# A change to a kernel

A Trainium2 kernel in raw Bass. Each change is traced through the code before it is run; then its result is given, and at the end why.

## The inputs

The reference program's inputs, by name, type and shape:

~~~text
x: float32 [6250, 64]
src: int32 [200000]
dst: int32 [200000]
edge_attr_16: float32 [200000, 16]
edge_weight: float32 [200000]
edge_weight_n2: float32 [200000]
L0_gnn_W1n: float32 [64, 128]
L0_gnn_b1n: float32 [128]
L0_gnn_W1r: float32 [64, 128]
L0_gnn_Wl1: float32 [64, 128]
L0_gnn_bl1: float32 [128]
L0_gnn_W2n: float32 [128, 64]
L0_gnn_b2n: float32 [64]
L0_gnn_W2r: float32 [128, 64]
L0_gnn_Wl2: float32 [128, 64]
L0_gnn_bl2: float32 [64]
L2_gnn_W: float32 [64, 64]
L2_gnn_b: float32 [64]
L2_gnn_deg_coeff: float32 [2]
L2_gnn_coeff_param: float32 [3]
L2_gnn_scale_param: float32 [1]
L3_gnn_W: float32 [64, 64]
L3_gnn_w_att: float32 [1, 144]
L3_gnn_bias: float32 [64]
~~~

## The kernel

This version passes the check below. Parts that the changes do not touch are left out, as marked.

~~~python
from contextlib import ExitStack
import numpy as np
import concourse.bass as bass
from concourse import mybir
F32 = mybir.dt.float32
I32 = mybir.dt.int32
BF16 = mybir.dt.bfloat16
ALU = mybir.AluOpType
ACT = mybir.ActivationFunctionType
AX = mybir.AxisListType.X
P = 128
N = 6250
E = 200000
D = 64
NB = 49
# ... lines 16 to 22 left out
W = 66
# ... lines 24 to 34 left out
FORCE = 0.0
class Sem:
    def __init__(self, at, o=0):
        self.at, self.o, self.n = at, o, 0
    def by(self, ins, k=1):
        ins.then_inc(self.at, k)
        self.n += k
        return ins
def gnn_kernel(nc, x, src, dst, eattr, ew, ew2, W1n, b1n, W1r, Wl1, bl1, W2n, b2n, W2r, Wl2, bl2,
               W2g, b2g, dcoef, cpar, spar, W3, watt, bias3, out):
    with ExitStack() as ctx:
        def sb(name, shape, dt=F32):
            return ctx.enter_context(nc.sbuf_tensor(name, shape, dt))
        def sem(name):
            return Sem(ctx.enter_context(nc.semaphore(name)))
# ... lines 50 to 59 left out
        AD = dram("AD", (NB, P, NB * P), BF16)
# ... lines 61 to 68 left out
        U = sb("U", [P, 20800])
        EDG = sb("EDG", [P, 6 * C])
# ... lines 71 to 73 left out
        X = sb("X", [P, NB, D])
        A = sb("A", [P, NB, W])
        T = sb("T", [P, NB, W])
        MISC = sb("MISC", [P, 13 * P])
        trilo, triup, triin, onesf, Wst, W2c, wtmp, small, small2 = (MISC[:, P * n:P * n + P] for n in range(9))
        catT, hT = (MISC[:, P * n:P * n + 2 * P].rearrange("p (a f) -> p a f", a=2) for n in (9, 11))
        ident = sb("ident", [P, P])
# ... lines 81 to 94 left out
        sc = sb("sc", [P, 48])
        deg = sb("deg", [P, NB])
        rdeg = sb("rdeg", [P, NB])
        dis = sb("dis", [P, NB])
        nod = sb("nod", [P, 8, NB])
        flag = sb("flag", [1, 4], I32)
        edge = sb("edge", [P, 8, NB])
        ps = [ctx.enter_context(nc.psum_tensor(f"ps{i}", [P, 512], F32)) for i in range(8)]
# ... lines 103 to 112 left out
        def part(start, n):
            assert start + n <= 20800
            return U[:, start:start + n]
        def on(s, o):
            return Sem(s.at, o)
        dv, ac = sem("dve_step"), sem("act_step")
# ... lines 119 to 375 left out
        o2 = 1280
        LT = [t.bitcast(BF16) for t in (part(o2, 180), part(o2 + 180, 180), EDG[:, 9180:9360])]
        NL = len(LT)
        L_ = [l[:, 0:4 * CP].rearrange("p (f c k) -> p f c k", f=2, k=2) for l in LT]
        LF = [l[:, 4 * CP:2 * NF * CP].rearrange("p (c f k) -> p c f k", f=8, k=2) for l in LT]
        o2 += 360
        OH = [part(o2 + 882 * i, 882).bitcast(BF16).rearrange("p (c i k) -> p c i k", c=CP, k=2) for i in range(2)]
        o2 += 1764
        HC = CP // 2
# ... lines 385 to 391 stand in the diff
        XW = 3 * D + 1
        Xs = EDG[:, 0:4729].bitcast(BF16)[:, 0:NB * XW].rearrange("p (b f) -> p b f", f=XW)
        Xs3 = Xs[:, :, 0:3 * D].rearrange("p b (s f) -> p b s f", s=3)
        NHB = 3
        NH7, GH = 7, 7 * P
        HOT = [EDG[:, 4730 + 896 * i:4730 + 896 * i + 896].bitcast(BF16).rearrange("p (s c r) -> p s c r", s=2, r=P) for i in range(NHB)]
        OS, OD = ([h[:, s, :, :] for h in HOT] for s in range(2))
        rst = [EDG[:, 7802 + P * i:7802 + P * i + P].bitcast(BF16) for i in range(2)]
        RK = EDG[:, 8058:8940].bitcast(BF16).rearrange("p (j c k) -> p j c k", j=NB, k=2)
        shim = EDG[:, 8940:8958].bitcast(BF16).rearrange("p (c k) -> p c k", k=2)
        sdb = [EDG[:, 8958 + 98 * i:9056 + 98 * i].bitcast(BF16).rearrange("p (b s c) -> p b s c", b=NH7, s=2) for i in range(2)]
# ... lines 403 to 413 left out
        rec_t, rec_ev = sem("rec_turned"), sem("rec_evac")
        src_hot, off_mm, off_ev, run_mm = sem("src_hot"), sem("off_mm"), sem("off_evac"), sem("run_mm")
        rank_ok, fld_hot, slot_mm, slot_ev, slot_ea = sem("rank_ok"), sem("field_hot"), sem("slot_mm"), sem("slot_evac"), sem("slot_evac_act")
# ... lines 417 to 419 left out
        hid, relu, outp, t_out, x_in = sem("hidden"), sem("relu"), sem("layer_out"), sem("t_out"), sem("x_in")
        row_t, row_ev = sem("rows_t"), sem("rows_ev")
        x_ok = on(spl_a, 2)
        xadd = [part(o2 + 6272 + D * i, D) for i in range(2)]
        over_in, over_t, bounds_t = sem("over_in"), sem("over_t"), sem("bounds_t")
        root_in, root_out = sem("root_in"), sem("root_out")
# ... lines 426 to 431 stand in the diff
            for k in range(NB * NH7):
                i, b, r = k // NH7, k % NH7, k % NHB
# ... lines 434 to 439 stand in the diff
            def biased(i):
                pool.wait_ge(t_out.at, i + 1)
                x_in.by(pool.tensor_tensor(X[:, i, :], X[:, i, :], xadd[i % 2], ALU.add))
                pool.wait_ge(x_in.at, i + 1)
# ... lines 444 to 456 left out
        def pairs_act(act):
            def node_terms():
                act.wait_ge(ld_x.at, 32)
                spl_a.by(act.activation(Xs3[:, :, 0, :], X[:, :, :], ACT.Copy))
                act.wait_ge(spl_d.at, 1)
                spl_a.by(act.activation(Xs3[:, :, 1, :], A[:, :, 0:D], ACT.Copy))
# ... lines 463 to 469 left out
            def dense(i, n):
# ... lines 471 to 493 left out
                elif n == 11:
                    act.wait_ge(row_t.at, i + 1)
# ... lines 496 to 498 left out
                elif n == 12:
                    act.wait_ge(row_ev.at, i + 1)
# ... lines 501 to 503 left out
            def count(i, n):
# ... lines 505 to 507 left out
                if n == 0 and i >= NPW:
                    act.wait_ge(ad_st[i % NPW].at, 16 * (i // NPW))
# ... lines 510 to 515 left out
            for t in range(LAST):
# ... lines 517 to 530 left out
                if e is not None:
                    act.wait_ge(slot_mm.at, 2 * e + 2)
                    if e >= 2:
                        act.wait_ge(hot8.at, NH7 * (e - 1))
# ... lines 535 to 537 left out
                    slot_ea.by(act.activation(E3[:, e, 2:4, :].rearrange("p f j -> p (f j)"), ps[3][:, 2 * NB:4 * NB], ACT.Copy))
# ... lines 539 to 556 left out
                if i is not None:
                    count(i, 5)
                if d is not None:
                    dense(d, 9)
                if i is not None:
# ... lines 562 to 567 stand in the diff
                act.wait_ge(rw_st[r].at, rw_st[r].n)
            act.wait_ge(root_in.at, 1)
            root_out.by(act.activation(nod[:, 0, :], nod[:, 1, :], ACT.Sqrt))
        def pairs_pe(pe):
            def records(j):
                pe.wait_ge(rc_ld[j % 2].at, 16 * (j // 2 + 1))
                if j:
                    pe.wait_ge(rec_ev.at, j)
# ... lines 576 to 579 left out
            def offsets(j):
                pe.wait_ge(src_hot.at, j + 1)
                pe.wait_ge(rec_ev.at, j + 1)
# ... lines 583 to 621 left out
            def count(i, n):
                g, m = groups[n]
                gg = i * NG4 + n
                pe.wait_ge(hot8.at, NH7 * i + (g + m - 1) // 7 + 1)
# ... lines 626 to 644 left out
            def dense(i, n):
                q = i % 2
                if n == 4:
                    pe.wait_ge(cat_d.at, i + 1)
                    pe.wait_ge(cat_x.at, i + 1)
                    pe.wait_ge(row_ev.at, i + 1)
                    cat_t.by(pe.transpose(ps[7][:, 0:P], cat[q], ident[:, :]))
                elif n == 6:
                    pe.wait_ge(cat_ev.at, i + 1)
                    hid.by(pe.matmul(ps[7][:, P:2 * P], Wst, catT[:, q, :], start=True, stop=True))
                elif n == 8:
                    pe.wait_ge(relu.at, i + 1)
                    outp.by(pe.matmul(ps[7][:, 2 * P:3 * P], hT[:, q, :], W2c, start=True, stop=True))
                elif n == 2:
                    if i:
                        pe.wait_ge(t_out.at, i)
                    pe.wait_ge(slot_ea.at, i + 1)
                    pe.transpose(ps[7][0:NB, 0:P], E3v[:, i, :, 0], ident[:, :])
                    row_t.by(pe.transpose(ps[7][0:NB, P:2 * P], E3v[:, i, :, 1], ident[:, :]))
            pe.wait_ge(const_b.at, 1)
# ... lines 665 to 670 stand in the diff
                    count(d, 9)
                    use(d, 8)
                if j is not None:
                    offsets(j)
                if d is not None:
# ... lines 676 to 722 left out
                    count(i, 7)
                    use(i, 6)
                if jb is not None:
                    slots(jb, 1, 0, 3)
                    slots(jb, 1, 3, 6)
# ... lines 728 to 736 stand in the diff
            dve.wait_ge(side_st.at, 64)
            def node_terms():
                dve.wait_ge(spl_a.at, 1)
                spl_d.by(dve.tensor_tensor(A[:, :, 0:D], X[:, :, :], Xs3[:, :, 0, :], ALU.subtract))
                spl_d.by(dve.memset(Xs[:, :, 3 * D:XW], 1.0))
                dve.wait_ge(spl_a.at, 2)
                dve.wait_ge(spl_d.at, 1)
                spl_d.by(dve.tensor_tensor(A[:, :, 0:D], A[:, :, 0:D], Xs3[:, :, 1, :], ALU.subtract))
                dve.wait_ge(spl_d.at, 3)
                spl_d.by(dve.tensor_copy(Xs3[:, :, 2, :], A[:, :, 0:D]))
            def own():
                dve.wait_ge(dv.at, dv.n)
            def sources(j):
                L, o_ = L_[j % NL], OH[j % 2]
                dve.wait_ge(rec_ev.at, j + 1)
                if j:
                    dve.wait_ge(src_hot.at, j)
                dv.by(dve.scalar_tensor_tensor(shim, L[:, 1, :, :], float(j), L[:, 0, :, :], ALU.is_equal, ALU.mult))
                own()
# ... lines 756 to 758 left out
                src_hot.by(dve.tensor_tensor(o_, bc(i2v.unsqueeze(1), [P, CP, NB, 2]), bc(shim.unsqueeze(2), [P, CP, NB, 2]), ALU.is_equal))
# ... lines 760 to 765 left out
            def rank_hots(j, h):
                k = 2 * j + h
                dve.wait_ge(rank_ok.at, k + 1)
                if k >= 2:
                    dve.wait_ge(slot_mm.at, k - 1)
                dv.by(dve.tensor_tensor(OHR[h], bc(r2v.unsqueeze(1), [P, HC, P, 2]),
                                        bc(RK[:, j, HC * h:HC * h + HC, :].unsqueeze(2), [P, HC, P, 2]), ALU.is_equal))
# ... lines 773 to 779 left out
            def hots(i, b):
                k = NH7 * i + b
                r = k % NHB
                dve.wait_ge(slot_ev.at, i + 1)
                if k >= NHB:
                    kk = k - NHB
                    dve.wait_ge(count4.at, NG4 * (kk // NH7) + (7 * (kk % NH7) + 6) // 4 + 1)
                    dve.wait_ge(hot_st[r].at, 32 * (k // NHB))
# ... lines 788 to 790 left out
            def dense(i, n):
                q = i % 2
                if n == 2:
                    dve.wait_ge(agg.at, i + 1)
                    dv.by(dve.tensor_reduce(A[:, i, 0:D], ps[6][:, 0:3 * D].rearrange("p (s f) -> p f s", f=D), AX, ALU.add))
                    dv.by(dve.tensor_copy(deg[:, i:i + 1], ps[6][:, 3 * D:XW]))
# ... lines 797 to 802 stand in the diff
                    node_terms()
                for n in range(NG4):
                    if j is not None:
                        if n == 0:
                            sources(j)
                        elif n in (4, 9):
                            ranks(j, (4, 9).index(n))
                    if jb is not None:
                        if n in (0, 5):
                            rank_hots(jb, (0, 5).index(n))
                        elif n in (1, 6):
                            fields(jb, (1, 6).index(n), 0, 5)
                        elif n in (3, 8):
                            fields(jb, (3, 8).index(n), 5, HC)
                    if d is not None:
# ... lines 818 to 834 stand in the diff
            dv.by(dve.tensor_tensor(dis[:, :], dis[:, :], nod[:, 5, :], ALU.mult))
            own()
        def normalise(dve, bl, step, root_i, root_o, done, scratch=None):
            x_, t_ = X[:, bl, :], T[:, bl, 0:D] if scratch is None else scratch
            dve.wait_ge(step.at, step.n)
            step.by(dve.tensor_reduce(nod[:, 0, bl], x_, AX, ALU.add))
# ... lines 841 to 843 left out
            step.by(dve.tensor_tensor(x_, x_, wide(nod[:, 0, :], bl), ALU.subtract))
            dve.wait_ge(step.at, step.n)
            step.by(dve.tensor_tensor(t_, x_, x_, ALU.mult))
            dve.wait_ge(step.at, step.n)
            step.by(dve.tensor_reduce(nod[:, 1, bl], t_, AX, ALU.add))
# ... lines 849 to 853 left out
            done.by(dve.tensor_tensor(x_, x_, wide(nod[:, 3, :], bl), ALU.mult))
            dve.wait_ge(done.at, done.n)
# ... lines 856 to 858 left out
        def attention_rows(dve, bl, step, done, scratch=None):
            g = [P, bl.stop - bl.start, D]
            s_ = A[:, bl, 0:D] if scratch is None else scratch
            step.by(dve.tensor_tensor(s_, T[:, bl, 0:D], bc(war[:, 80:144].unsqueeze(1), g), ALU.mult))
            dve.wait_ge(step.at, step.n)
            step.by(dve.tensor_reduce(T[:, bl, D], s_, AX, ALU.add))
            dve.wait_ge(step.at, step.n)
# ... lines 866 to 903 stand in the diff
            pool.wait_ge(msk_ld.at, msk_ld.o + 16)
            for g in range(NGB):
                bl = slice(GB * g, GB * g + GB)
                if g:
                    pool.wait_ge(msk_ok.at, msk_ok.o + 2 * g)
                    msk_d.by(pool.memset(mdif[:, :, 0:1], 1.0))
                    msk_d.by(pool.memset(mdif[:, :, P:P + 1], 1.0))
                msk_d.by(pool.tensor_tensor(mdif[:, :, 1:P], mdst[:, bl, 1:P], mdst[:, bl, 0:P - 1], ALU.subtract))
                pool.wait_ge(msk_d.at, msk_d.o + 4 * g + 3)
                msk_d.by(pool.tensor_scalar(mdif, mdif, 0.0, 1.0, ALU.is_equal, ALU.subtract))
                pool.wait_ge(msk_d.at, msk_d.o + 4 * g + 4)
                msk_ok.by(pool.tensor_scalar(mboth[:, bl, 0, :], mdif[:, :, 0:P], BIG, None, ALU.mult))
                msk_ok.by(pool.tensor_scalar(mboth[:, bl, 1, :], mdif[:, :, 1:P + 1], -1.0, None, ALU.mult))
            pool.wait_ge(msk_st.at, msk_st.o + 16 * NGB)
        def passes_sp(sp):
            msk_ld.by(sp.dma_start(mdst, ROWS3[1].rearrange("d (s r) -> s d r", r=P)), 16)
# ... lines 920 to 925 stand in the diff
                        msk_st.by(sp.dma_start(MSK[GB * g:GB * g + GB].rearrange("d s m r -> s d (m r)"),
                                               mboth[:, GB * g:GB * g + GB, :, :].rearrange("p d m r -> p d (m r)")), 16)
                    if i >= NA:
                        sp.wait_ge(row_mm.at, p * NB + i - NA + 1)
                    elif p:
                        sp.wait_ge(row_mm.at, last_row(r) + 1)
                    ar_ld[r].by(sp.dma_start(arow[r], AD[i]), 16)
        def project_pe(pe, b, wt, banks, done, sem_t, sem_ev, sem_mm, sem_out):
            h = len(banks) // 2
            pe.wait_ge(normed.at, done)
            if b >= h:
                pe.wait_ge(sem_ev.at, b - h + 1)
            sem_t.by(pe.transpose(ps[banks[b % h]][0:D, 0:P], X[:, b, :], ident[:, :]))
# ... lines 939 to 946 left out
        def project_act(act, b, banks, sem_t, sem_ev, sem_mm):
# ... lines 948 to 951 left out
            sem_ev.by(act.activation(catT[0:D, b % 2, :], ps[banks[b % h]][0:D, 0:P], ACT.Copy))
        def passes_pe(pe):
            def due(i):
                g, b = due_steps(i)
                if g is not None:
# ... lines 957 to 979 stand in the diff
                due(i)
            project_mm(pe, NB - 1, Wg, (0, 1, 2, 3), pj_ev, pj_mm, pj_out)
        def passes_act(act):
            def due(i):
                g, b = due_steps(i)
                if g is not None:
                    norms(g - 1)
                if b is not None:
                    project_act(act, b, (0, 1, 2, 3), pj_t, pj_ev, pj_mm)
            def norms(g):
                bl = slice(GB * g, GB * g + GB)
                act.wait_ge(nr_i.at, g + 1)
                nr_o.by(act.activation(nod[:, 4, bl], nod[:, 1, bl], ACT.Sqrt))
                act.wait_ge(inv_ok.at, inv_ok.o + g + 1)
                act.wait_ge(ws_i.at, 2 * g + 1)
# ... lines 995 to 1006 stand in the diff
                act.wait_ge(xs_i.at, 2 * g + 1)
                cs_a.by(act.activation(XsB[:, bl, 0, :], T[:, bl, 0:D], ACT.Copy))
                act.wait_ge(xs_i.at, 2 * g + 2)
                cs_a.by(act.activation(XsB[:, bl, 1, :], A[:, bl, 0:D], ACT.Copy))
            for i in range(NB):
                due(i)
                if i % GB == GB - 1:
                    square_root(act, slice(i - GB + 1, i + 1), ln_i, ln_o)
            for i in range(NB, NB + GB):
                due(i)
            norms(NGB - 1)
        def passes_dve(dve):
            def due(i):
                g, b = due_steps(i)
                if g is not None:
                    lift(g * GB - 1)
                    norms(g - 1)
                if b is not None and b % GB:
                    lift(b - 1)
            def lift(b):
                dve.wait_ge(pj_mm.at, b + 1)
                pj_out.by(dve.tensor_tensor(T[:, b, 0:D], ps[2 + b % 2][:, 0:D], brow[:, 1, :], ALU.add))
            def norms(g):
                bl = slice(GB * g, GB * g + GB)
                dve.wait_ge(pj_out.at, pj_out.n)
                dvf.by(dve.tensor_tensor(A[:, bl, 0:D], T[:, bl, 0:D], T[:, bl, 0:D], ALU.mult))
                dve.wait_ge(dvf.at, dvf.n)
                dvf.by(dve.tensor_reduce(nod[:, 1, bl], A[:, bl, 0:D], AX, ALU.add))
                dve.wait_ge(dvf.at, dvf.n)
                nr_i.by(dve.tensor_scalar(nod[:, 1, bl], nod[:, 1, bl], TINY, None, ALU.max))
                ws_i.by(dve.scalar_tensor_tensor(X[:, bl, :], T[:, bl, 0:D], sc[:, 18:19], X[:, bl, :], ALU.mult, ALU.add))
                dve.wait_ge(nr_o.at, g + 1)
                inv_ok.by(dve.reciprocal(T[:, bl, D], nod[:, 4, bl]))
                dve.wait_ge(inv_ok.at, inv_ok.o + g + 1)
                dve.wait_ge(cs_a.at, NGB + 2 * NGB + 2 * g + 1)
                ws_i.by(dve.tensor_tensor(A[:, bl, 0:65], T[:, bl, 0:65], Ws[:, bl, 0, 0:65], ALU.subtract))
                dve.wait_ge(cs_a.at, NGB + 2 * NGB + 2 * g + 2)
# ... lines 1044 to 1058 stand in the diff
                    row_red.by(dve.tensor_reduce(A[:, i, 0:D], ps[4 + i % 4][:, 0:192].rearrange("p (s f) -> p f s", f=D), AX, ALU.add))
                    if p:
                        due(i)
                    if i % GB < GB - 1:
                        continue
                    g, bl = i // GB, slice(i - GB + 1, i + 1)
                    a_, x_ = A[:, bl, 0:D], X[:, bl, :]
                    dve.wait_ge(row_red.at, row_red.n)
                    dvf.by(dve.tensor_tensor(a_, a_, wide((dis if p else rdeg)[:, :], bl), ALU.mult))
                    dve.wait_ge(dvf.at, dvf.n)
                    dvf.by(dve.tensor_tensor(x_, x_, a_, ALU.add))
                    normalise(dve, bl, dvf, ln_i, ln_o, normed)
                    if p:
                        continue
                    xs_i.by(dve.tensor_tensor(T[:, bl, 0:D], x_, wide(dis[:, :], bl), ALU.mult))
                    dve.wait_ge(cs_a.at, NGB + 2 * g + 1)
                    xs_i.by(dve.tensor_tensor(a_, T[:, bl, 0:D], XsB[:, bl, 0, :], ALU.subtract))
                    dve.wait_ge(cs_a.at, NGB + 2 * g + 2)
                    dvf.by(dve.tensor_tensor(a_, a_, XsB[:, bl, 1, :], ALU.subtract))
                    dve.wait_ge(dvf.at, dvf.n)
                    xs_o.by(dve.tensor_copy(XsB[:, bl, 2, :], a_))
            for i in range(NB, NB + GB):
                due(i)
            lift(NB - 1)
            norms(NGB - 1)
            dve.wait_ge(ws_o.at, NGB)
# ... lines 1085 to 1087 left out
        NR = 6
# ... lines 1089 to 1107 left out
        rows_ld = [sem(f"rows_ld{i}") for i in range(NR)]
# ... lines 1109 to 1111 left out
        os_ld = [sem(f"os_ld{i}") for i in range(4)]
# ... lines 1113 to 1131 left out
        def pairs3_sp(sp):
            def columns(n):
                r, c0 = n % NR, G * n
                if n >= NR:
                    sp.wait_ge(r_got.at, n - NR + 1)
                rows_ld[r].by(sp.dma_start(rw[r], ROWS[c0:c0 + G, :, :].rearrange("c f r -> (c f r)").partition_broadcast(P)), 16)
            def hots(m):
                if m >= 4:
                    sp.wait_ge(os_ld[m % 4].at, 16 * (m // 4))
# ... lines 1141 to 1143 left out
            sp.wait_ge(row_mm.at, 2 * NB)
            sp.wait_ge(msk_st.at, msk_st.o + 16 * NGB)
# ... lines 1146 to 1178 left out
        def pairs3_pe(pe):
# ... lines 1180 to 1199 left out
            def spread(m):
# ... lines 1201 to 1203 left out
                pe.wait_ge(os_ld[m % 4].at, 16 * (m // 4 + 1))
# ... lines 1205 to 1209 left out
            pe.wait_ge(ws_o.at, NGB)
# ... lines 1211 to 1221 left out
        def pairs3_act(act):
            def columns(n):
                if n % 3 == 0:
                    r = n % NR
                    act.wait_ge(rows_ld[r].at, 16 * (n // NR + 1))
                    ac.by(act.activation(rw[r], rw[r], ACT.Abs, bias=negp[:, 0:1]))
                    act.wait_ge(ac.at, ac.n)
                    hot_a.by(act.activation(rw[r], rw[r], ACT.Relu, bias=1.0, scale=-1.0))
# ... lines 1230 to 1268 left out
        def pairs3_dve(dve):
            def columns(n):
                if n % 3:
                    r = n % NR
                    dve.wait_ge(rows_ld[r].at, 16 * (n // NR + 1))
                    hot_d.by(dve.tensor_scalar(rw[r], rw[r], iotap[:, 0:1], None, ALU.is_equal))
# ... lines 1275 to 1303 left out
            def normal(g, q):
                bl = slice(GB * g, GB * g + GB)
                x_, t_ = X[:, bl, :], T[:, bl, 0:D]
# ... lines 1307 to 1320 left out
                elif q == 7:
                    dve.wait_ge(ln_o.at, ln_i.n)
# ... lines 1323 to 1327 left out
            for n in range(NLAST):
# ... lines 1329 to 1345 left out
                if g is not None:
                    dve.wait_ge(p3_out.at, GB * g + GB)
                    dve.wait_ge(normed.at, normed.n)
                    attention_rows(dve, slice(GB * g, GB * g + GB), dvf, att, rows_s)
            dve.wait_ge(att.at, NGB)
# ... lines 1351 to 1380 left out
        masks = [MISC[0:NB, 1365 + P * i:1365 + P * i + P].bitcast(BF16).rearrange("p (m r) -> p m r", m=2) for i in range(2)]
        identh = ident[0:NB, 0:NB].bitcast(BF16).rearrange("p (r h) -> p r h", h=2)[:, :, 1]
# ... lines 1383 to 1396 left out
        pre_m, pre_w = on(summed, NB), on(agg, NB)
        ost, odt = on(c_got, NG), on(r_got, NG)
        hg, hev = on(r_used, NG), on(pj_t, NB)
        mk_ld = [on(ad_st[0], 16 * ((NB + 1) // 2)), on(ad_st[1], 16 * (NB // 2))]
        vop, rop = on(cat_t, NB), on(cat_ev, NB)
        zok, ztr, ylok, ytr = on(coef, NB), on(coll, NB), on(p3_t, NB), on(p3_ev, NB)
        ysok, ymm, miok, alg = on(p3_mm, NB), on(p3_out, NB), on(pj_ev, NB), on(pj_mm, NB)
        exi, exo = on(pj_out, NB), on(row_mm, 2 * NB)
        vok, rok = on(row_red, 2 * NB), on(ws_o, NGB)
        look, sprd, redd = on(nr_o, NGB), on(cs_d, NGB), on(xs_o, NGB)
# ... lines 1407 to 1414 stand in the diff
            return (k // G, k % G, k) if 0 <= k < NT else (None, None, None)
        GV, GR = (), ()
        def value_at(eng, k):
            d, g = k // G, k % G
            if g in GV:
                eng.wait_ge(vop.at, vop.o + d * len(GV) + GV.index(g) + 1)
            else:
                eng.wait_ge(vok.at, vok.o + d * (G - len(GV)) + sum(h not in GV for h in range(g + 1)))
        def rest_at(eng, k):
            d, g = k // G, k % G
            if g in GR:
                eng.wait_ge(rop.at, rop.o + d * len(GR) + GR.index(g) + 1)
            else:
                eng.wait_ge(rok.at, rok.o + d * (G - len(GR)) + sum(h not in GR for h in range(g + 1)))
# ... lines 1429 to 1431 left out
        def pairs4_sp(sp):
            def sources(u):
# ... lines 1434 to 1436 left out
                elif u == 4:
# ... lines 1438 to 1456 left out
            sp.wait_ge(att.at, NGB)
# ... lines 1458 to 1482 left out
        def seven(g):
            return slice(G * g, G * g + G)
# ... lines 1485 to 1585 left out
        def pairs4_dve(dve):
# ... lines 1587 to 1610 left out
            def targets(u):
                r, n = u % NRL, cells(u)
                dve.wait_ge(dlo_ld[r].at, dlo_ld[r].o + 16 * (u // NRL + 1))
                odt.by(dve.tensor_scalar(drow2[r][:, 0:n], drow2[r][:, 0:n], iotap[:, 0:1], None, ALU.is_equal))
            def own():
                dve.wait_ge(dvf.at, dvf.n)
            def last_norm(u):
# ... lines 1618 to 1622 left out
                a_, x_ = A[:, al, 0:D], X[:, bl, :]
# ... lines 1624 to 1655 left out
            for t in range(LASTT):
# ... lines 1657 to 1710 left out
                if d is not None:
                    dve.wait_ge(ymm.at, ymm.o + d + 1)
                    pm = ps[4][:, 0:4 * NB].rearrange("p (s f) -> p s f", f=4)
                    dvf.by(dve.tensor_reduce(sm4, pm[:, :, 0:3], AX, ALU.add))
                    dvf.by(dve.tensor_scalar(t4, pm[:, :, 3], BIG, -BIG, ALU.mult, ALU.add))
                    own()
                    dvf.by(dve.scalar_tensor_tensor(w4, sm4, RIf[:, d, 0:1], t4, ALU.add, ALU.add))
                    own()
                    dvf.by(dve.tensor_reduce(m4[:, 1:2], w4, AX, ALU.max))
                    own()
                    dvf.by(dve.tensor_scalar(RIf[:, d, 3:4], m4[:, 1:2], 0.2, m4[:, 1:2], ALU.mult, ALU.max))
                    dvf.by(dve.tensor_scalar(top, m4[:, 1:2], 0.2, m4[:, 1:2], ALU.mult, ALU.max))
                    own()
                    dvf.by(dve.tensor_tensor(RIf[:, d, 4:5], top, RI[:, d, 3:4], ALU.subtract))
                    dvf.by(dve.tensor_tensor(rest, top, RI[:, d, 3:4], ALU.subtract))
                    own()
                    miok.by(dve.tensor_tensor(RIf[:, d, 5:6], rest, RI[:, d, 4:5], ALU.subtract))
                d = block4(t, 26)
                if d is not None:
                    dve.wait_ge(sprd.at, sprd.o + G * (d + 1))
                    redd.by(dve.tensor_reduce(A[:, d % NA4, 0:65], ps[6 + d % 2][:, 0:195].rearrange("p (s f) -> p f s", f=65), AX, ALU.add))
                last_norm(t - 26)
        def again(s):
            return Sem(s.at)
        dvs = again(dvf)
        ring0 = part(0, K * W).rearrange("p (k f) -> p k f", f=W)
        ring1 = part(K * W, K * W).rearrange("p (k f) -> p k f", f=W)
        srcf = part(2 * K * W, C)
        zs = part(2 * K * W + C, NB * D)
# ... lines 1740 to 1747 stand in the diff
        z_tab, z_tabst = again(hot_d), again(c_got)
        zl_i, zl_o, z_norm = again(r_got), again(c_ev), again(r_used)
        zp_t, zp_ev, zp_mm, zp_out = again(coef), again(vm_a), again(vm_p), again(spr)
        z_len, z_root = again(coll), again(p3_t)
        z_coef, z_bro, z_hot, z_sum, z_val, z_add = again(p3_ev), again(p3_mm), again(p3_out), again(att), again(t5_st), again(ax_st)
        z_ends = sem("z_ends")
        z_acc, z_att, z_t5 = again(rows_ld[0]), again(rows_ld[1]), again(rows_ld[2])
        zx_st = again(rows_ld[3])
        every = slice(0, NB)
# ... lines 1757 to 1759 left out
        carry = part(16410, 2 * W).rearrange("p (a f) -> p a f", f=W)
        inc = part(16410 + 2 * W, W)
        idx2 = part(16410 + 3 * W, K).bitcast(I32)
        eq0 = part(2 * K * W, C)
# ... lines 1764 to 1769 left out
        z_set_pe, z_set_dve = again(ar_ld[1]), again(ar_ld[2])
        def slow_sp(sp):
            sp.wait_ge(z_zero.at, 5)
# ... lines 1773 to 1798 left out
        def slow_pool(pool):
            z_zero.by(pool.iota(spare, pattern=[[P, NB]], base=EP, channel_multiplier=1, **z_imp))
            z_zero.by(pool.iota(trf, pattern=[[0, 1]], base=NP, channel_multiplier=1, **z_imp))
            for t, table in enumerate((x, T2, T3)):
                if t:
                    pool.wait_ge(z_tabst.at, 16 * t)
                for b, (k0, n) in enumerate(BLOCKS):
                    if t == 0 and b == 0:
                        pool.wait_ge(z_zero.at, 8)
# ... lines 1808 to 1814 left out
                pool.wait_ge(z_st.at, 96)
# ... lines 1816 to 1849 left out
        def slow_pe(pe):
            pe.wait_ge(z_zero.at, 6)
# ... lines 1852 to 1861 left out
            pe.wait_ge(z_zero.at, 8)
# ... lines 1863 to 1900 left out
        def slow_dve(dve):
# ... lines 1902 to 1930 left out
            dve.wait_ge(z_zero.at, 6)
# ... lines 1932 to 1971 left out
            for t in range(3):
                for b, (k0, n) in enumerate(BLOCKS):
                    dve.wait_ge(z_got[t].at, 16 * (k0 + n))
# ... lines 1975 to 1984 left out
                if t == 0:
                    dve.wait_ge(z_x.at, 32)
# ... lines 1987 to 2017 left out
            for b, (k0, n) in enumerate(BLOCKS):
                RA, RC = ring0[:, 0:n, :], ring1[:, 0:n, :]
                dve.wait_ge(z_got[3].at, 32 * (k0 + n))
# ... lines 2021 to 2077 left out
        end_got = [sem(f"end_got{i}") for i in range(NGB)]
# ... lines 2079 to 2132 left out
        def tail_dve(dve):
            dve.wait_ge(z_st.at, 80)
# ... lines 2135 to 2196 left out
            for g in range(NGB):
                bl = slice(GB * g, GB * g + GB)
                a_, x_ = A[:, bl, 0:D], X[:, bl, :]
# ... lines 2200 to 2210 left out
        met_head, met_layers, met_end = sem("met_head"), again(met_l2), sem("met_end")
        block = ctx.enter_context(nc.Block())
        def crowded(eng):
            eng.sem_inc(met_head.at, 1)
            eng.wait_ge(met_head.at, 5)
            return eng.value_load(flag[0:1, 0:1], min_val=0, max_val=1) == 1
        def meet(eng, m):
            eng.sem_inc(m.at, 1)
            eng.wait_ge(m.at, 5)
# ... lines 2220 to 2308 left out
~~~

## The check

Each version is built for the chip and then run in the instruction-level simulator with its race detector on. The run must end, and the outputs must be finite and agree with the reference within bounds. A version can fail by a data race, a semaphore race, a deadlock, NaN or inf, wrong values, a read of memory that it has not written, or a refusal by the build. The simulator fills memory that was never written with NaN and refuses most reads of bytes that still belong to an earlier tile. The race detector takes semaphore waits and drains, with what follows from them, as order. Queue order serves between TensorE's matmuls and transposes, except in the row-tile case below; on another engine it does not order a compute instruction's write after an earlier compute instruction's read, whatever the distance. It also counts as data races, when nothing orders them, two engines on one PSUM bank and 32-partition quadrant, reads included; two matmuls from different row tiles of one tiling mode into one bank and quadrant; and two Pool instructions in which different Q7 cores both read or both write the same 16 partitions, the cores being counted from each operand's start partition. A wait on an engine's compute instruction covers its earlier compute instructions. Most reads of SBUF or PSUM bytes last written under another tensor's name are refused, padding included.

## Change 1, to the kernel above

~~~diff
--- before.py
+++ after.py
@@ -385,7 +385,7 @@
         OHR = [part(o2 + 1152 * i, 1152).bitcast(BF16).rearrange("p (c r k) -> p c r k", c=HC, k=2) for i in range(2)]
         o2 += 2304
         FR = [part(o2 + 3528 * i, 3528).bitcast(BF16).rearrange("p (c f i k) -> p c f i k", c=HC, f=8, k=2) for i in range(2)]
-        o2 += 7056
+        o2 += 7056 + 4
         NPW = 2
         prow = [part(o2 + 3136 * i, 3136).bitcast(BF16) for i in range(NPW)]
         assert o2 + 6272 <= 20800
@@ -426,6 +426,57 @@
         ad_st = [sem(f"ad_st{i}") for i in range(NPW)]
         rw_st = [sem(f"rw_st{i}") for i in range(2)]
         hot_st = [sem(f"hot_st{i}") for i in range(NHB)]
+        dvf = sem("fast_step")
+        GB = 7
+        NA = 3
+        NGB = NB // GB
+        arow = [part(NB * 64 * i, NB * 64).bitcast(BF16) for i in range(NA)]
+        lower = NA * NB * 64
+        upper = lower + NB * 99
+        XsB = part(upper, NB * 96).bitcast(BF16).rearrange("p (b s f) -> p b s f", s=3, f=D)
+        XsA = [part(o, 7 * 96).bitcast(BF16).rearrange("p (b s f) -> p b s f", s=3, f=D)
+               for o in [lower + 672 * g for g in range(5)] + [20800 - 1344, 20800 - 672]]
+        Ws = part(lower, NB * 99).bitcast(BF16).rearrange("p (b s f) -> p b s f", s=3, f=W)
+        ar_ld = [sem(f"ar_ld{i}") for i in range(NA)]
+        row_mm, row_red = sem("row_mm"), sem("row_red")
+        cs_a, cs_d = sem("cs_act"), sem("cs_dve")
+        xa_r, xa_m = on(src_hot, NB), on(rec_ev, NB)
+        xs_i, xs_o = sem("xs_i"), sem("xs_o")
+        ln_i, ln_o, normed = sem("ln_i"), sem("ln_o"), sem("normed")
+        pj_t, pj_ev, pj_mm, pj_out = sem("pj_t"), sem("pj_ev"), sem("pj_mm"), sem("pj_out")
+        nr_i, nr_o = sem("nr_i"), sem("nr_o")
+        inv_ok = on(row_t, NB)
+        ws_i, ws_o = sem("ws_i"), sem("ws_o")
+        TINY = 2.0 ** -126
+        def seven(g):
+            return slice(GB * g, GB * g + GB)
+        def last_row(r):
+            return max(i for i in range(NB) if i % NA == r)
+        def due_steps(i):
+            done = i // GB - 1
+            return (done if i % GB == 0 and done >= 1 else None), (i - GB if i >= GB else None)
+        AHEAD = 2
+        def row_ready(eng, p, i):
+            r = i % NA
+            if p == 0 and i < AHEAD:
+                eng.wait_ge(hot_st[r].at, 32 * len(range(r, NB * NH7, NHB)) + 16)
+            else:
+                eng.wait_ge(ar_ld[r].at, 16 * (i // NA + 1 + p * (last_row(r) // NA + 1) - (r < AHEAD)))
+        def first_terms_act(act, g):
+            act.wait_ge(t_out.at, GB * g + GB)
+            cs_a.by(act.activation(XsA[g][:, :, 0, :], T[:, seven(g), 0:D], ACT.Copy))
+        def second_terms_act(act, g):
+            act.wait_ge(xa_r.at, xa_r.o + g + 1)
+            xa_m.by(act.activation(XsA[g][:, :, 1, :], A[:, seven(g), 0:D], ACT.Copy))
+        def first_terms_dve(dve, g):
+            dve.wait_ge(cs_a.at, g + 1)
+            xa_r.by(dve.tensor_tensor(A[:, seven(g), 0:D], T[:, seven(g), 0:D], XsA[g][:, :, 0, :], ALU.subtract))
+        def third_terms_dve(dve, g):
+            dve.wait_ge(xa_m.at, xa_m.o + g + 1)
+            dve.wait_ge(xa_r.at, xa_r.o + g + 1)
+            cs_d.by(dve.tensor_tensor(XsA[g][:, :, 2, :], A[:, seven(g), 0:D], XsA[g][:, :, 1, :], ALU.subtract))
+        def terms_due(t):
+            return {NB + 1: (0, 1, 2), NB + 2: (3, 4), NB + 3: (5,)}.get(t, ())
         def at_step(t):
             return [b if 0 <= b < NB else None for b in (t, t - 1, t - 2, t - 3, t - 4)]
         def pairs_sp(sp):
@@ -434,6 +485,10 @@
                 sp.wait_ge(hot8.at, k + 1)
                 hot_st[r].by(sp.dma_start(OND[i, :, GH * b:GH * b + GH], OD[r].rearrange("p c r -> p (c r)")), 16)
                 hot_st[r].by(sp.dma_start(OSD[7 * b:7 * b + 7, :, P * i:P * i + P].rearrange("j p r -> p j r"), OS[r]), 16)
+            sp.wait_ge(slot_mm.at, 2 * NB)
+            for r in range(AHEAD):
+                sp.wait_ge(ad_st[r].at, 16)
+                hot_st[r].by(sp.dma_start(arow[r], AD[r]), 16)
             for r in range(NHB):
                 sp.wait_ge(hot_st[r].at, hot_st[r].n)
         def pairs_pool(pool):
@@ -562,6 +617,15 @@
                     count(i, 6)
                     count(i, 7)
                     count(i, 8)
+                if t == NB + 1:
+                    act.wait_ge(slot_mm.at, 2 * NB)
+                for g in terms_due(t):
+                    first_terms_act(act, g)
+                    if g:
+                        second_terms_act(act, g - 1)
+            first_terms_act(act, NGB - 1)
+            second_terms_act(act, NGB - 2)
+            second_terms_act(act, NGB - 1)
             for r in range(NPW):
                 act.wait_ge(ad_st[r].at, ad_st[r].n)
             for r in range(2):
@@ -665,6 +729,9 @@
             records(0)
             for t in range(LAST):
                 j, jb, e, i, d = at_step(t)
+                if t == NB + 2:
+                    pe.wait_ge(over_in.at, 1)
+                    over_t.by(pe.transpose(ps[0][0:1, 0:P], sc[:, 36:37], ident[:, :]))
                 if e is not None:
                     slots(e, 1, 6, HC)
                 if d is not None:
@@ -728,9 +795,6 @@
                 if i is not None:
                     count(i, 8)
                     use(i, 7)
-            pe.wait_ge(over_in.at, 1)
-            pe.wait_ge(row_ev.at, NB)
-            over_t.by(pe.transpose(ps[7][0:1, 0:P], sc[:, 36:37], ident[:, :]))
         def pairs_dve(dve):
             dve.wait_ge(dv.at, dv.n)
             dve.wait_ge(rec_st.at, 16 * (len(RUNS) + 1))
@@ -797,6 +861,16 @@
                     dv.by(dve.tensor_scalar(nod[:, 1, i:i + 1], ps[6][:, 3 * D:XW], 1.0, None, ALU.max))
                     own()
                     summed.by(dve.reciprocal(rdeg[:, i:i + 1], nod[:, 1, i:i + 1]))
+            def overflow():
+                dv.by(dve.tensor_reduce(sc[:, 39:40], RK.rearrange("p j c k -> p (j c k)"), AX, ALU.max))
+                dv.by(dve.tensor_scalar(sc[:, 37:38], sc[:, 38:39], 143.5, None, ALU.subtract))
+                own()
+                over_in.by(dve.scalar_tensor_tensor(sc[:, 36:37], sc[:, 39:40], P - 0.5, sc[:, 37:38], ALU.subtract, ALU.max))
+            def overflow_flag():
+                dve.wait_ge(over_t.at, 1)
+                bounds_t.by(dve.tensor_reduce(sc[0:1, 35:36], ps[0][0:1, 0:P], AX, ALU.max))
+                dve.wait_ge(bounds_t.at, 1)
+                dv.by(dve.tensor_scalar(flag[0:1, 0:1], sc[0:1, 35:36], FORCE, None, ALU.is_gt))
             for t in range(LAST):
                 j, jb, e, i, d = at_step(t)
                 if t == 1:
@@ -818,17 +892,19 @@
                         dense(d, n)
                     if i is not None and (n % 2 or n == 0):
                         hots(i, (n + 1) // 2)
+                    if n == 4 and t == NB + 1:
+                        overflow()
+                    elif n == 4 and t == NB + 2:
+                        overflow_flag()
+                for g in terms_due(t):
+                    first_terms_dve(dve, g)
+                    if g:
+                        third_terms_dve(dve, g - 1)
+            root_in.by(dve.tensor_scalar(nod[:, 5, :], deg[:, :], 0.5, None, ALU.is_ge))
+            first_terms_dve(dve, NGB - 1)
+            third_terms_dve(dve, NGB - 2)
+            third_terms_dve(dve, NGB - 1)
             dve.wait_ge(x_ok.at, x_ok.o + NB)
-            own()
-            dv.by(dve.tensor_reduce(sc[:, 39:40], RK.rearrange("p j c k -> p (j c k)"), AX, ALU.max))
-            root_in.by(dve.tensor_scalar(nod[:, 5, :], deg[:, :], 0.5, None, ALU.is_ge))
-            dv.by(dve.tensor_scalar(sc[:, 37:38], sc[:, 38:39], 143.5, None, ALU.subtract))
-            own()
-            over_in.by(dve.scalar_tensor_tensor(sc[:, 36:37], sc[:, 39:40], P - 0.5, sc[:, 37:38], ALU.subtract, ALU.max))
-            dve.wait_ge(over_t.at, 1)
-            bounds_t.by(dve.tensor_reduce(sc[0:1, 35:36], ps[7][0:1, 0:P], AX, ALU.max))
-            dve.wait_ge(bounds_t.at, 1)
-            dv.by(dve.tensor_scalar(flag[0:1, 0:1], sc[0:1, 35:36], FORCE, None, ALU.is_gt))
             dve.wait_ge(root_out.at, 1)
             dv.by(dve.reciprocal(dis[:, :], nod[:, 0, :]))
             own()
@@ -866,38 +942,11 @@
             step.by(dve.tensor_tensor(s_, T[:, bl, 0:D], bc(war[:, 0:64].unsqueeze(1), g), ALU.mult))
             dve.wait_ge(step.at, step.n)
             done.by(dve.tensor_reduce(T[:, bl, D + 1], s_, AX, ALU.add))
-        dvf = sem("fast_step")
-        GB = 7
-        NA = 3
-        NGB = NB // GB
-        arow = [part(NB * 64 * i, NB * 64).bitcast(BF16) for i in range(NA)]
-        lower = NA * NB * 64
-        upper = lower + NB * 99
-        XsA, XsB = (part(o, NB * 96).bitcast(BF16).rearrange("p (b s f) -> p b s f", s=3, f=D) for o in (lower, upper))
-        Ws = part(lower, NB * 99).bitcast(BF16).rearrange("p (b s f) -> p b s f", s=3, f=W)
-        ar_ld = [sem(f"ar_ld{i}") for i in range(NA)]
-        row_mm, row_red = sem("row_mm"), sem("row_red")
-        cs_a, cs_d = sem("cs_act"), sem("cs_dve")
-        xa_r, xa_m = on(src_hot, NB), on(rec_ev, NB)
-        xs_i, xs_o = sem("xs_i"), sem("xs_o")
-        ln_i, ln_o, normed = sem("ln_i"), sem("ln_o"), sem("normed")
-        pj_t, pj_ev, pj_mm, pj_out = sem("pj_t"), sem("pj_ev"), sem("pj_mm"), sem("pj_out")
-        nr_i, nr_o = sem("nr_i"), sem("nr_o")
-        inv_ok = on(row_t, NB)
-        ws_i, ws_o = sem("ws_i"), sem("ws_o")
-        TINY = 2.0 ** -126
-        def seven(g):
-            return slice(GB * g, GB * g + GB)
-        def last_row(r):
-            return max(i for i in range(NB) if i % NA == r)
-        def due_steps(i):
-            done = i // GB - 1
-            return (done if i % GB == 0 and done >= 1 else None), (i - GB if i >= GB else None)
         msk_ld, msk_st = on(rw_st[0], 32 * ((NB + 1) // 2)), on(rw_st[1], 32 * (NB // 2))
         msk_ok, msk_d = on(rec_t, NB), on(rank_ok, 2 * NB)
         mdst = EDG[0:NB, 0:3136].bitcast(BF16)[:, 0:NB * P].rearrange("p (d r) -> p d r", r=P)
         mboth = EDG[0:NB, 3136:9408].bitcast(BF16).rearrange("p (d m r) -> p d m r", m=2, r=P)
-        mdif = U[0:NB, upper + NB * 96:upper + NB * 96 + GB * 129].rearrange("p (d r) -> p d r", r=129)
+        mdif = MISC[0:NB, 0:GB * 129].rearrange("p (d r) -> p d r", r=129)
         def passes_pool(pool):
             msk_d.by(pool.memset(mdif[:, :, 0:1], 1.0))
             msk_d.by(pool.memset(mdif[:, :, P:P + 1], 1.0))
@@ -920,6 +969,8 @@
             for p in range(2):
                 for i in range(NB):
                     r = i % NA
+                    if p == 0 and i < AHEAD:
+                        continue
                     if p and i % GB == GB - 1:
                         g = i // GB
                         sp.wait_ge(msk_ok.at, msk_ok.o + 2 * g + 2)
@@ -957,23 +1008,34 @@
                     project_mm(pe, g * GB - 1, Wg, (0, 1, 2, 3), pj_ev, pj_mm, pj_out)
                 if b is not None:
                     project_pe(pe, b, Wg, (0, 1, 2, 3), NGB + b // GB + 1, pj_t, pj_ev, pj_mm, pj_out)
-            for p in range(2):
-                for i in range(NB):
-                    r, q = i % NA, 4 + i % 4
-                    pe.wait_ge(ar_ld[r].at, 16 * (i // NA + 1 + p * (last_row(r) // NA + 1)))
+            def columns(p, i, j0, j1):
+                r, q = i % NA, 4 + i % 4
+                if j0 == 0:
+                    row_ready(pe, p, i)
                     if i >= 4:
                         pe.wait_ge(row_red.at, p * NB + i - 3)
                     elif p:
                         pe.wait_ge(row_red.at, NB - (NB - 1 - i) % 4)
-                    for j in range(NB):
-                        if i == 0 and j % GB == 0:
-                            if p:
-                                pe.wait_ge(xs_o.at, j // GB + 1)
-                            else:
-                                pe.wait_ge(cs_d.at, j // GB + 1)
-                        ins = pe.matmul(ps[q][:, 0:192], arow[r][:, P * j:P * j + P],
-                                        (XsB if p else XsA)[:, j, :, :].rearrange("p s f -> p (s f)"), start=(j == 0), stop=(j == NB - 1))
+                for j in range(j0, j1):
+                    if i == 0 and j % GB == 0:
+                        if p:
+                            pe.wait_ge(xs_o.at, j // GB + 1)
+                        else:
+                            pe.wait_ge(cs_d.at, j // GB + 1)
+                    x_ = XsB[:, j, :, :] if p else XsA[j // GB][:, j % GB, :, :]
+                    ins = pe.matmul(ps[q][:, 0:192], arow[r][:, P * j:P * j + P], x_.rearrange("p s f -> p (s f)"),
+                                    start=(j == 0), stop=(j == NB - 1))
+                if j1 == NB:
                     row_mm.by(ins)
+            for p in range(2):
+                for i in range(2):
+                    columns(p, i, 0, NB - GB)
+                for i in range(2):
+                    columns(p, i, NB - GB, NB)
+                    if p:
+                        due(i)
+                for i in range(2, NB):
+                    columns(p, i, 0, NB)
                     if p:
                         due(i)
             for i in range(NB, NB + GB):
@@ -995,12 +1057,6 @@
                 cs_a.by(act.activation(Ws[:, bl, 0, 0:65], T[:, bl, 0:65], ACT.Copy))
                 act.wait_ge(ws_i.at, 2 * g + 2)
                 cs_a.by(act.activation(Ws[:, bl, 1, 0:65], A[:, bl, 0:65], ACT.Copy))
-            for g in range(NGB + 1):
-                if g < NGB:
-                    cs_a.by(act.activation(XsA[:, seven(g), 0, :], T[:, seven(g), 0:D], ACT.Copy))
-                if g:
-                    act.wait_ge(xa_r.at, xa_r.o + g)
-                    xa_m.by(act.activation(XsA[:, seven(g - 1), 1, :], A[:, seven(g - 1), 0:D], ACT.Copy))
             for g in range(NGB):
                 bl = slice(GB * g, GB * g + GB)
                 square_root(act, bl, ln_i, ln_o)
@@ -1044,15 +1100,6 @@
                 dvf.by(dve.tensor_tensor(A[:, bl, 0:65], A[:, bl, 0:65], Ws[:, bl, 1, 0:65], ALU.subtract))
                 dve.wait_ge(dvf.at, dvf.n)
                 ws_o.by(dve.tensor_copy(Ws[:, bl, 2, 0:65], A[:, bl, 0:65]))
-            for g in range(NGB + 1):
-                if g < NGB:
-                    dve.wait_ge(cs_a.at, g + 1)
-                    xa_r.by(dve.tensor_tensor(A[:, seven(g), 0:D], T[:, seven(g), 0:D], XsA[:, seven(g), 0, :], ALU.subtract))
-                if g:
-                    dve.wait_ge(xa_m.at, xa_m.o + g)
-                    dve.wait_ge(xa_r.at, xa_r.o + g)
-                    cs_d.by(dve.tensor_tensor(XsA[:, seven(g - 1), 2, :], A[:, seven(g - 1), 0:D], XsA[:, seven(g - 1), 1, :], ALU.subtract))
-            dve.wait_ge(cs_d.at, NGB)
             for p in range(2):
                 for i in range(NB):
                     dve.wait_ge(row_mm.at, p * NB + i + 1)
@@ -1407,8 +1454,8 @@
         od_ld = [on(os_ld[i], 16 * len(range(i, NG, 4))) for i in range(4)]
         n4_i, n4_o, n4_done, out4 = on(xs_i, 2 * NGB), sem("n4_root"), sem("n4_done"), sem("out4")
         slo_ld = [on(rows_ld[i], 16 * len(range(i, NG, NR))) for i in range(NRW)]
-        dlo_ld = [on(hot_st[i], 32 * len(range(i, NB * NH7, NHB))) for i in range(2)] \
-            + [on(ar_ld[i], 32 * len(range(i, NB, NA))) for i in range(NA)]
+        dlo_ld = [on(hot_st[i], 32 * len(range(i, NB * NH7, NHB)) + 16 * (i < AHEAD)) for i in range(2)] \
+            + [on(ar_ld[i], 32 * len(range(i, NB, NA)) - 16 * (i < AHEAD)) for i in range(NA)]
         tail_ld = [sem(f"tail_ld{i}") for i in range(5)]
         def due4(t, off):
             k = t - off
@@ -1740,8 +1787,8 @@
         same = part(2 * K * W + C + NB * D, P)
         both = part(2 * K * W + C + NB * D + P, P)
         vsum = part(2 * K * W + C + NB * D + 2 * P, D)
-        z_zero, z_st, z_x = again(row_mm), again(row_red), again(cs_a)
-        z_got = [again(s) for s in (cs_d, rows_ld[4], rows_ld[5], ar_ld[0])]
+        z_zero, z_st, z_x = again(row_mm), again(row_red), again(os_ld[0])
+        z_got = [again(s) for s in (os_ld[1], rows_ld[4], rows_ld[5], ar_ld[0])]
         z_scan, z_rows = again(xs_i), again(xs_o)
         z_inc, z_carry, z_fix, z_agg, z_read = again(ln_i), again(ln_o), again(normed), again(pj_t), again(pj_ev)
         z_cat, z_t, z_ct, z_h, z_r, z_o, z_x2 = again(pj_mm), again(pj_out), again(nr_i), again(nr_o), again(ws_i), again(ws_o), again(hot_a)
~~~

### Trace

1. The diff in order.
 - `o2 += 7056 + 4` moves `prow` and `xadd` by four words.
 - The pass names move ahead of the pairs functions. `XsA` becomes seven pieces. `row_ready`, `terms_due` and the four term helpers are new.
 - `pairs_sp` loads `arow[0:2]` early on `hot_st`.
 - `pairs_act` and `pairs_dve` build `XsA` at steps 50 to 52 and after the loop.
 - `pairs_pe` transposes the overflow column into `ps[0]` at step 51. `overflow` runs on DVE at 50 and `overflow_flag` at 51. `root_in` loses the `own()` before it.
 - `mdif` moves to `MISC`. `passes_sp` skips two loads. `passes_pe` splits rows 0 and 1 at column 42.
 - The old term loops go. `dlo_ld`, `z_x` and `z_got` are renumbered.

2. Layout of U in words. `o2` runs 1280, 1640, 3404 (OHR), 5708 (FR), then 12768 (`prow`), which ends at 19040. `xadd` takes 19040 to 19168. `lower` is 3·3136 = 9408, so pieces 0 to 4 take 9408 to 12768. The last two take 19456 to 20128 and 20128 to 20800. The four words keep piece 4 (12096 to 12768) off `prow[0]`. XsB is 14259 to 18963 and meets no piece. Lines 403 to 413 are left out, so nothing printed shows another user above 19168.

3. Does ACT overwrite FR while PE reads it? FR[1] is 9236 to 12764, under pieces 0 to 4. At step 50 `e` is 48 and `slots(e, 1, 6, HC)` issues the last slots. ACT then runs `act.wait_ge(slot_mm.at, 2 * NB)`, that is 98. PE consumed the DVE writes of FR before that count, so both the writes and the reads are ordered. The same value is already awaited as `2 * e + 2` in that step, so it adds no hang.

4. Can the ACT/DVE term chain deadlock? ACT at 50 does first 0, first 1, second 0, first 2, second 1. DVE does first 0, first 1, third 0, first 2, third 1. First g on DVE needs `cs_a` g+1; second g needs `xa_r` 49+g+1; third g needs `xa_m` 49+g+1. Each producer stands earlier on the other engine. At 51 the groups are 3 and 4, at 52 group 5, after the loop group 6. `t_out` needs 21 at step 50, where `d` is 46, and 42 at step 52, where `d` is 48; group 6 needs 49 after the loop. ACT's printed hot wait at 50 is 7·47, met by DVE at step 49. No printed wait reaches forward.

5. A and T. DVE overwrites A of group g after `cs_a`, which follows `t_out` 7g+7, so that group's layer has left. ACT reads A after `xa_r`; DVE subtracts after both `xa_m` and `xa_r`. `seven` is redefined later with `G`, and closures bind the last definition; the removed term loops called the same name from inside the passes, so the slice they got is the one used here.

6. Shared semaphores. `xa_r` sits on `src_hot` from 49 and `xa_m` on `rec_ev` from 49. Could the new increments meet an old wait? PE's `rec_ev` 49 and `src_hot` 49 in `offsets(48)` precede its last slots, hence `slot_mm` 98, hence ACT's step 3 wait and everything after it. DVE's wait in `sources(48)` is at step 48. Ordered.

7. Early loads. SP first passes `hot8` 343, then `slot_mm` 98, then `ad_st[r]` 16. Store 2 on `ad_st[0]` follows ACT's wait for 16, so 16 means row 0 landed. `hot_st[0]` has 115 pairs, 3680, plus 16; PE waits 3696, the full total, so partial counts of two DMAs cannot satisfy it. The Trainium skill's DMA page warns that two DMAs in flight on one semaphore can satisfy an intermediate count; on `hot_st` PE waits only for totals. DVE's last slot wait, 3648 at k = 342, precedes `hot8` 343. `arow[0:2]` covers 0 to 6272: OH, OHR and FR were read by PE before 98, and LT was read by DVE to make fields PE consumed. Words 0 to 1280 are given out in omitted lines.

8. Load counts in the passes. For p = 0, i = 3, `row_ready` wants 16·(1+1−1) = 16, the first `ar_ld[0]` load. For p = 1, i = 0 it wants 16·(1+17−1) = 272; pass 0 gave 16 loads and this is the seventeenth. i = 2 gets 16 unreduced. Row 48 in pass 0 wants 16·16, also right. `dlo_ld` subtracts one load on `ar_ld` and adds one on `hot_st`, matching.

9. Split rows in PE. Row 0 accumulates in bank 4 and row 1 in bank 5. The PSUM page of the Trainium skill says a starting matmul clears bits within its own bank and quadrants, so interleaving two banks keeps both sums. Row 0 awaits `cs_d` 1 to 6, then 7 at j = 42. Row 1's first 42 columns run after `cs_d` 6. In pass 1, `arow[1]` needs `row_mm` 47 and row 0 needs 49, both from pass 0. `row_mm` still rises in row order. The dropped DVE wait for `cs_d` 7 is covered, since DVE awaits `row_mm` 1 and row 0 awaited 7.

10. `root_in` without `own()`: is `deg[:, 48]` read unordered? The copy is on `dv` in `dense` at n = 2; the `own()` before `summed` waits for all `dv` to that point, and it precedes `root_in`. `nod[:, 1, 48]` is covered by that same `own()`. `nod[:, 5, :]` is read after `root_out`, which follows `root_in`.

11. Overflow. `rank_hots` at step 49 waited `rank_ok` 98, so RK is complete before its reduction at 50. `own()` guards `sc[:, 39]` and `sc[:, 37]`. PE at 51 waits `over_in`, and DVE waits `over_t` at n = 4 of 51; PE reaches it with only step 50 behind it, so no cycle. Does `ps[0]` clash? At 51 `j`, `jb` and `e` are None, so records, offsets and slots are over. Count's banks are in omitted lines 626 to 644, so they cannot be excluded by sight; agg uses `ps[6]`, dense `ps[7]`, slots `ps[3]`. The final `own()` still covers `flag`.

12. `mdif` in `MISC[0:49, 0:903]` covers trilo to wtmp and seven words of `small`; `catT` starts at 1152. Pool runs after `crowded`, where all five engines meet, and PE's reads of `Wst` and `W2c` ended before `t_out` 49. Where `Wg` lies is not printed. In the slow path, `cs_a` and `cs_d`, now advanced in pairs, are replaced by two `os_ld`, which pairs does not advance.

13. Weighing: no printed line yields a fault. The riskiest access is ACT's write of `XsA` over FR while pairs still runs; `act.wait_ge(slot_mm.at, 2 * NB)` with the four-word shift closes it. What remains is unprinted: `ps[0]`, the low words of U, and `MISC` users. The forecast is a pass, with a data race as the chief alternative.

Verdict before the run: it passes the check (chance of passing: 75 in 100).

### Result

The version passed the check. It also gave the right result on a Trainium2 chip.

## Why change 1 passed

A near version failed with a data race:

~~~text
RaceCondition: Single-core race (core 0)
READ(T) without proper synchronization with prior op WRITE(T) which is Activation instruction #1515, but this READ is only synchronized with Activation instructions through #1514.
Prior Instruction I-8258 : ACT Activation wait:S[layer_out]>=49 out=[dt.float32@T_set+3168:[[3234, 128], [1, 64]]] in=[dt.float32@ps7_set+256:[[512, 128], [1, 64]], 0, 1, 0] func=ActivationFunctionType.Copy 
Current Instruction I-8264 : ACT Activation out=[dt.bfloat16@U_set+40256:[[41600, 128], [192, 7], [1, 64]]] in=[dt.float32@T_set+2772:[[3234, 128], [66, 7], [1, 64]], 0, 1, 0] func=ActivationFunctionType.Copy  update:S[cs_act]++1
~~~

From that version to this one:

~~~diff
--- before.py
+++ after.py
@@ -464,6 +464,6 @@
                 eng.wait_ge(ar_ld[r].at, 16 * (i // NA + 1 + p * (last_row(r) // NA + 1) - (r < AHEAD)))
         def first_terms_act(act, g):
-            if g < NGB:
-                cs_a.by(act.activation(XsA[g][:, :, 0, :], T[:, seven(g), 0:D], ACT.Copy))
+            act.wait_ge(t_out.at, GB * g + GB)
+            cs_a.by(act.activation(XsA[g][:, :, 0, :], T[:, seven(g), 0:D], ACT.Copy))
         def second_terms_act(act, g):
             act.wait_ge(xa_r.at, xa_r.o + g + 1)
~~~

The easiest place to break is ACT reading back its own output. In the near version's message, the prior write fills T from 3168 (48·66, node block 48), waiting `S[layer_out]>=49`. The current read starts at 2772 (42·66), spans seven blocks and goes to `U_set+40256`, word 20128. That is `XsA[6]`, so it is the `first_terms_act(act, NGB - 1)` call after the loop.

Both are Activation instructions. The read was synchronized only through #1514, one short of the writer #1515.

The differing lines add `act.wait_ge(t_out.at, GB * g + GB)`, which asks for 49 when g is 6. The increment of `t_out` is in omitted lines. The message prints no update on the T write itself, so the increment likely sits on a later Activation instruction; a wait on that one covers the earlier T write, and the added wait cleared the race.

The deciding rule comes from the message: ACT's queue order alone does not order its read after its own write. The Trainium skill's VectorE page agrees for the chip, reporting stale same-engine reads without a semaphore.

In the earlier kernel the same copy stood in `passes_act`, after `act.wait_ge(root_in.at, 1)`. `root_in` there followed DVE's `x_ok` wait for all 49 blocks, likely the protection. Here `root_in` comes before that wait, and the copy runs before ACT's `root_in` wait.

The trace in hindsight. The reasons covered the deciding line without naming its danger. Step 4 computed the `t_out` counts (21, 42, 49) and used them against deadlock. Step 5 cited "`t_out` 7g+7" for A. Neither asked whether ACT's read of its own T write needs that wait, and step 13 named XsA over FR as riskiest instead. 

Step 2 on words above 19168, step 7 on words 0 to 1280, step 11 on `ps[0]`, and step 12 on `Wg` and other `MISC` users rested on left-out lines. The pass settles these for the simulated run, and the right chip result agrees with it.

To carry over. When a copy is moved forward on the engine that also produced its input, check that a semaphore wait covers the producer's last write, here block 48 for group 6; program order on ACT was not accepted as that wait.
